# A change to a kernel

A Trainium2 kernel in raw Bass. Each change is traced through the code before it is run; then its result is given, and at the end why.

## The inputs

From the reference program:

~~~python
kernel_name = 'mk_flamingo_gated_d4_seqx_r8_97fbf6'
~~~

The reference program's inputs, by name, type and shape:

~~~text
x: float32 [2, 512, 128]
ctx_1024: float32 [2, 77, 128]
mask_1x1xSxS2_bk1: bool [1, 1, 512, 77]
mask_BxSx1_ik1: int32 [2, 512, 1]
g_xattn: float32 [4]
g_ffn: float32 [4]
L0_xattn_Wq: float32 [128, 128]
L0_xattn_Wk: float32 [128, 128]
L0_xattn_Wv: float32 [128, 128]
L0_xattn_Wp: float32 [128, 128]
L0_xattn_bp: float32 [128]
L0_xattn_lq1: float32 [4]
L0_xattn_lk1: float32 [4]
L0_xattn_lq2: float32 [4]
L0_xattn_lk2: float32 [4]
L0_xattn_subln_w: float32 [8]
L0_ffn_router_w: float32 [128, 8]
L0_ffn_w1: float32 [8, 128, 512]
L0_ffn_w2: float32 [8, 512, 128]
L1_xattn_Wq: float32 [128, 128]
L1_xattn_bq: float32 [128]
L1_xattn_Wk: float32 [128, 128]
L1_xattn_bk: float32 [128]
L1_xattn_Wv: float32 [128, 128]
L1_xattn_bv: float32 [128]
L1_xattn_Wo: float32 [128, 128]
L1_xattn_bo: float32 [128]
L1_ffn_W_r: float32 [128, 128]
L1_ffn_W_k: float32 [128, 128]
L1_ffn_W_v: float32 [128, 128]
L1_ffn_mu_r: float32 [128]
L1_ffn_mu_k: float32 [128]
L2_xattn_Wq: float32 [128, 128]
L2_xattn_bq: float32 [128]
L2_xattn_Wk: float32 [128, 128]
L2_xattn_bk: float32 [128]
L2_xattn_Wv: float32 [128, 128]
L2_xattn_bv: float32 [128]
L2_xattn_Wo: float32 [128, 128]
L2_xattn_bo: float32 [128]
L2_ffn_router_w: float32 [8, 128]
L2_ffn_router_bias: float32 [8]
L2_ffn_sw1: float32 [128, 256]
L2_ffn_sw3: float32 [128, 256]
L2_ffn_sw2: float32 [256, 128]
L2_ffn_ew1: float32 [8, 128, 128]
L2_ffn_ew2: float32 [8, 128, 128]
L3_xattn_Wq: float32 [128, 128]
L3_xattn_bq: float32 [128]
L3_xattn_Wk: float32 [128, 128]
L3_xattn_bk: float32 [128]
L3_xattn_Wv: float32 [128, 128]
L3_xattn_bv: float32 [128]
L3_xattn_Wo: float32 [128, 128]
L3_xattn_bo: float32 [128]
L3_ffn_mosa_router_w: float32 [128, 8]
L3_ffn_mosa_wqkv: float32 [128, 8, 192]
L3_ffn_mosa_wo: float32 [512, 128]
L3_ffn_dense_wqkv: float32 [128, 8, 192]
L3_ffn_dense_wo: float32 [512, 128]
~~~

## The kernel

This version passes the check below. Parts that the changes do not touch are left out, as marked.

~~~python
from contextlib import ExitStack
import numpy as np
import concourse.bass as bass
from concourse import mybir
F32 = mybir.dt.float32
I32 = mybir.dt.int32
U8 = mybir.dt.uint8
ALU = mybir.AluOpType
ACT = mybir.ActivationFunctionType
AX = mybir.AxisListType
D = 128
B = 2
# ... lines 13 to 15 left out
TB = T // 128
SK = 77
# ... lines 18 to 20 left out
EPS = 1e-5
# ... lines 22 to 24 left out
ATTN = [dict(layer=0, nsub=4, nh=8, qd=32, mrow=32, scale=0.5),
        dict(layer=2, nsub=2, nh=8, qd=64, mrow=64, scale=8 ** -0.5),
        dict(layer=3, nsub=2, nh=4, qd=64, mrow=64, scale=128 ** -0.5)]
# ... lines 28 to 33 stand in the diff
SEL = T // 8
FIRST_SPARSE = 4
SPARSE = [(0, "columns"), (0, "ranks")]
# ... lines 37 to 45 left out
def signals(c):
    units = B * c["nsub"]
    parts = units * len(c["chunks"])
    first = B if c["layer"] == 0 else 0
    return dict(q_zeroed=1, keys=1, k_placed=1, values=B, v_placed=B, query=B if c["layer"] == 0 else units, q_placed=units,
                k_built=units, scores=units * TB, max_taken=units * TB, max_rows=units, max_placed=units,
                shifted=parts, probs=parts, weighed=parts, p_masked=parts if c["layer"] == 2 else 0, o_taken=units,
                dens=B, recs=B, rec_bcast=B * c["nsub"] // 2, normed=first, att_raw=first, att_sq=first, rms_ms=first, rms_eps=first, rms_r=first,
                rms_wide=first, rms_bcast=first, att_done=B, projected=B, y_placed=B)
POOL_SET = dict(ones=11, iota=12, keep=14, mask3=15, slots=19, last=24)
def before(a, name):
    return sum(signals(c)[name] for c in ATTN[:a])
def columns(*widths):
    at, out = 0, {}
    for name, w in widths:
        out[name] = (at, at + w)
        at += w
    out["_"] = at
    return out
CONST = columns(("ident", 128), ("center", 128), ("tri", 128), ("ones", 128), ("mean", 1),
                ("head8", 16), ("head8mean", 16), ("block8", 128), ("firstw", 64), ("slot0", 64),
                ("slotid", 8), ("vmask8", 320), ("vmask16", 192), ("vone8", 40), ("vone16", 12),
                ("kmask4", 8), ("kmask8", 8), ("kmask16", 4))
CONST3 = columns(("causal", 128), ("ropec", 512), ("ropes", 512), ("tab", 256), ("iota64", 64))
COLS = columns(("g", 8), ("lq1", 4), ("lk1", 4), ("lq2", 4), ("lk2", 4), ("subln", 1), ("bp", 1),
               ("bo1", 1), ("bo2", 1), ("bo3", 1), ("bq1", 1), ("mur", 1), ("muk", 1),
               ("bq2", 2), ("bk2", 2), ("bq3", 2), ("bk3", 2), ("rbias", 64))
ROWS = columns(("bk1", 128), ("bv1", 128), ("bv2", 128), ("bv3", 128))
def constants():
    c = np.zeros((128, CONST["_"]), np.float32)
# ... lines 76 to 82 left out
    put("ones", np.ones((128, 128)))
    put("mean", np.full((128, 1), 1.0 / D))
# ... lines 85 to 122 left out
def build(nc, A, out):
    with ExitStack() as ctx:
        sems = {}
        def S(name):
            if name not in sems:
                sems[name] = ctx.enter_context(nc.semaphore(name))
            return sems[name]
        def sb(name, shape, dt=F32):
            return ctx.enter_context(nc.sbuf_tensor(name, shape, dt))
        PS = ctx.enter_context(nc.psum_tensor("PS", [128, 8, 512], F32))
# ... lines 133 to 137 left out
        ctxr = sb("ctxr", [128, B, 8 * SK])
        ctxf = ctxr[:].rearrange("p b k -> p (b k)")
        wa = sb("wa", [128, 4, 4, 128])
        wa0, wa1, wa2, wa3 = (wa[:, n] for n in range(4))
# ... lines 142 to 159 left out
        def C(name, p=128):
            lo, hi = CONST[name]
            return cst[0:p, lo:hi]
# ... lines 163 to 168 left out
        def R(name):
            lo, hi = ROWS[name]
            return rows[0:1, lo:hi]
# ... lines 172 to 176 left out
        mhalf = sb("mhalf", [128, 64])
# ... lines 178 to 181 left out
        kT = sb("kT", [64, 4, B * SK])
        keys = sb("keys", [128, 8 * 8 * SK])
        half_ = 4 * 8 * SK
        KA = [keys[:, :].rearrange("p (b s k) -> p b s k", b=B, s=4),
# ... lines 186 to 189 left out
        VA = [va8, va8, sb("va16", [128, B, 2, 3, 68])]
        PTB = sb("PTB", [128, 8, T])
        QA = PTB[:].rearrange("p (b s) t -> p b s t", b=B)
# ... lines 193 to 201 left out
        rms = sb("rms", [128, B, 64])
        rmsr = sb("rmsr", [128, B, TB, 16])
# ... lines 204 to 242 left out
        loads = [[("xT", x[:]), ("const", cst[:])],
# ... lines 244 to 249 left out
                 [("wa3", wa3), ("minus2", keys[64:68, half_:half_ + 16 * SK])],
                 [("const3", cst3[:]), ("wd", wd[:]), ("wod", wod[:]), ("wom", wom[:])],
                 [("wm", wm[:])]]
        lot = {name: n for n, group in enumerate(loads) for name, _ in group}
        @block.sync
        def _(sp):
            for n, group in enumerate(loads):
                if n == lot["wm"]:
                    sp.wait_ge(S("x_ready"), 2 * 6)
                if n == lot["minus1"]:
                    sp.wait_ge(S("x_ready"), 2)
                for name, dst in group:
                    if name == "minus0":
                        sp.wait_ge(S("pool_set"), 1)
                    shape, src = dst.shape, A[name]
                    if len(shape) == 3:
                        src = src.rearrange("p (a b) -> p a b", a=shape[1])
                    elif len(shape) == 4:
                        src = src.rearrange("p (a b c) -> p a b c", a=shape[1], b=shape[2])
                    sp.dma_start(dst, src).then_inc(S(f"loaded_{n}"), 16)
            for b in range(B):
                sp.wait_ge(S("x_ready"), 2 * 8 + b + 1 - 2)
                sp.dma_start(out[:, b * T:(b + 1) * T], x[:, b * T:(b + 1) * T]).then_inc(S("stored"), 16)
            sp.wait_ge(S("stored"), 16 * B)
        def arrived(eng, *names):
            for n in sorted({lot[name] for name in names}):
                eng.wait_ge(S(f"loaded_{n}"), 16 * len(loads[n]))
# ... lines 277 to 285 left out
        def _(pe):
            def mm(o, l, r, start=True, stop=True):
                return nc.tensor.matmul(o, l, r, start=start, stop=stop, skip_group_check=True)
            def layernorm(i):
                for b in range(B):
                    k = 2 * i + b + 1
                    if i == 0:
                        if b == 0:
                            arrived(pe, "xT", "const")
                    else:
                        pe.wait_ge(S("x_ready"), k - 2)
                    mm(PS[:, 2 * b, :], C("center"), xb[b]).then_inc(S("ln_centered"), 1)
                for b in range(B):
                    k = 2 * i + b + 1
                    pe.wait_ge(S("ln_act"), 2 * k - 1)
                    for t in range(TB):
                        last = mm(PS[:, 2 * b + 1, t:t + 1], sq[:, b, t * 128:(t + 1) * 128], C("mean"))
                    last.then_inc(S("ln_var"), 1)
                for b in range(B):
                    k = 2 * i + b + 1
                    pe.wait_ge(S("ln_rstd"), k)
                    for t in range(TB):
# ... lines 308 to 332 stand in the diff
                    pe.wait_ge(S("ln_h"), 2 * i + b + 1)
                    if a == 0:
                        mm(PS[:, 4 + b, :], w[:, 0, :], h[b]).then_inc(s_("query"), 1)
                    else:
                        if b == 1:
                            pe.wait_ge(s_("v_placed"), before(a, "v_placed") + 2)
                        for s in range(nsub):
                            mm(PS[0:qd, 4 + 2 * b + s, :], w[:, 0, s * qd:(s + 1) * qd], h[b]).then_inc(s_("query"), 1)
                units = [(b, s) for b in range(B) for s in range(nsub)]
                arrived(pe, f"minus{a}")
                pe.wait_ge(S("pool_set"), POOL_SET["ones"])
                pe.wait_ge(s_("q_zeroed"), before(a, "q_zeroed") + 1)
                def scores(u):
                    b, s = units[u]
                    if s == 0:
                        pe.wait_ge(s_("k_built"), before(a, "k_built") + nsub * (b + 1))
                        pe.wait_ge(s_("q_placed"), before(a, "q_placed") + nsub * (b + 1))
                    for t in range(TB):
# ... lines 351 to 353 left out
                        for j in range(c["rows"] // 308):
                            last = mm(PS[:, 2 * (n % 2) + j, 0:308], QA[:, b, s, t * 128:(t + 1) * 128],
                                      KA[a][:, b, s, j * 308:(j + 1) * 308])
                        last.then_inc(s_("scores"), 1)
                def maxima(u):
                    b, s = units[u]
                    pe.wait_ge(s_("max_taken"), before(a, "max_taken") + TB * (u + 1))
                    if u == 0:
                        pe.wait_ge(s_("q_placed"), before(a, "q_placed") + nsub * B)
                    for name, n in cleared(u):
                        pe.wait_ge(s_(name), before(a, name) + n)
                    for t in range(TB):
                        last = nc.tensor.transpose(PS[0:nh, 7, t * 128:(t + 1) * 128], mx[:, b, s, t, 0:nh], ident)
                    last.then_inc(s_("max_rows"), 1)
# ... lines 368 to 374 stand in the diff
                    nc_ = len(chunks)
                    pe.wait_ge(s_("max_placed"), before(a, "max_placed") + u + 1)
                    def pv(j):
                        g = u * nc_ + j
                        m = chunks[j][1]
# ... lines 380 to 382 left out
                        last = mm(PS[0:64 + nh, 6, :], VA[a][0:m, b, s % 2, j, :], PT[0:m, g % 4, :],
                                  start=(j == 0), stop=(j == nc_ - 1))
                        last.then_inc(s_("weighed"), 1)
                    for j, (c0, m) in enumerate(chunks):
# ... lines 387 to 389 left out
                        mm(PS[0:m, 4 + g % 2, :], KA[a][:, b, s, c0:c0 + m],
                           QA[:, b, s, :]).then_inc(s_("shifted"), 1)
# ... lines 392 to 396 left out
                            step()
                    pv(nc_ - 1)
# ... lines 399 to 404 stand in the diff
                        for s in range(nsub):
                            at = t * 32 + s * nh
                            last = nc.tensor.transpose(PS[:, 7, at:at + nh], den[0:nh, s, t * 128:(t + 1) * 128],
                                                       ident[0:nh, 0:nh])
                    last.then_inc(s_("dens"), 1)
                def spread(b, z):
                    if z == 0:
                        pe.wait_ge(s_("recs"), before(a, "recs") + b + 1)
# ... lines 413 to 422 left out
                def mean_squares(b):
                    pe.wait_ge(s_("att_sq"), before(a, "att_sq") + b + 1)
                    for t in range(TB):
                        last = mm(PS[:, 7, t * 16:(t + 1) * 16], sq[:, b, t * 128:(t + 1) * 128], C("head8mean"))
# ... lines 427 to 434 left out
                def project(b):
                    pe.wait_ge(s_("att_done"), before(a, "att_done") + b + 1)
                    mm(PS[:, 7, :], w[:, 3, :], att[:, b, :]).then_inc(s_("projected"), 1)
                def ending(b):
                    yield lambda: dens(b)
                    yield lambda: spread(b, 0)
# ... lines 441 to 446 stand in the diff
                def step():
                    if todo:
                        todo.pop(0)()
                scores(0)
                maxima(0)
                for u in range(len(units)):
# ... lines 453 to 456 left out
                    if units[u][1] == nsub - 1:
                        todo += ending(units[u][0])
                while todo:
                    step()
                pe.wait_ge(s_("y_placed"), before(a, "y_placed") + B)
            def moe():
                layernorm(1)
                arrived(pe, "rw0")
                for b in range(B):
                    pe.wait_ge(S("ln_h"), 2 + b + 1)
                    for t in range(TB):
                        n = b * TB + t
# ... lines 469 to 484 stand in the diff
                last.then_inc(S("moe_slots"), 1)
                for t in range(NT):
                    last = nc.tensor.transpose(PS[:, 6 + t // 4, (t % 4) * 128:(t % 4) * 128 + 128],
# ... lines 488 to 493 stand in the diff
                    if e >= 2:
                        pe.wait_ge(S("moe_gelu"), e - 1)
# ... lines 496 to 507 left out
                def combine(e):
# ... lines 509 to 515 left out
                for e in range(E):
                    if e + 1 < E:
                        up(e + 1)
                    if e >= 1:
                        combine(e - 1)
                    down(e)
                combine(E - 1)
            def linear():
                arrived(pe, "rows", "wa1")
                for b in range(B):
                    for j, bias in ((1, "bk1"), (2, "bv1")):
                        o = PS[0:SK, 4, (j - 1) * 256 + b * 128:(j - 1) * 256 + b * 128 + 128]
                        mm(o, ctxr[:, b, 0:SK], wa1[:, j, :], stop=False)
                        last = mm(o, C("ones", 1)[:, 0:SK], R(bias), start=False)
                last.then_inc(S("lin_kv"), 1)
                layernorm(2)
                pe.wait_ge(S("lin_kf"), 1)
                for b in range(B):
                    mm(PS[:, 5, b * 128:(b + 1) * 128], kf[:, b, :], vs[:, b, :])
                    last = mm(PS[:, 5, 256 + b * 16:256 + b * 16 + 16], kf[:, b, :], C("ones", SK)[:, 0:16])
# ... lines 536 to 605 left out
            def final_layer():
# ... lines 607 to 619 left out
                def values(n):
# ... lines 621 to 652 left out
                def weigh(u, k):
# ... lines 654 to 659 left out
                    at = hd // 2 * 192 + hd % 2 * 64
# ... lines 661 to 673 left out
                def sparse(b, s):
                    if s is None:
                        return
                    if (b, s) == (1, "gather"):
                        pe.wait_ge(S("x_ready"), 2 * 7 + 1)
# ... lines 679 to 741 left out
                for n in range(TB):
# ... lines 743 to 746 left out
                    values(n)
# ... lines 748 to 753 left out
                values(4)
                pe.wait_ge(S("sp_htok"), 2)
                values(5)
                scores(0)
                for n in (6, 7):
                    pe.wait_ge(S("d_v_placed"), n - 1)
                    values(n)
                pe.wait_ge(S("pool_set"), POOL_SET["slots"])
                maxima(0)
                for u in range(NU):
# ... lines 764 to 772 left out
                    if u == FIRST_SPARSE:
                        arrived(pe, "wm", "wod", "wom")
# ... lines 775 to 788 left out
                        spread(r - 1)
                    sparse(*slot(u, 2))
                pe.wait_ge(S("d_normed"), NU // 2 - 1)
# ... lines 792 to 804 stand in the diff
            A_ = nc.scalar.activation
            def layernorm(i):
                for b in range(B):
# ... lines 808 to 826 stand in the diff
                    for s in range(nsub):
                        if a == 0:
                            act.wait_ge(s_("query"), before(a, "query") + b + 1)
                            nc.scalar.copy(QA[0:qd, b, s, :],
                                           PS[s * qd:(s + 1) * qd, 4 + b, :]).then_inc(s_("q_placed"), 1)
                        else:
                            act.wait_ge(s_("query"), before(a, "query") + nsub * b + s + 1)
                            A_(QA[0:qd, b, s, :], PS[0:qd, 4 + 2 * b + s, :], ACT.Identity,
                               bias=V(qbias, qd, s)).then_inc(s_("q_placed"), 1)
                units = [(b, s) for b in range(B) for s in range(nsub)]
                chunks = c["chunks"]
                def place(u):
                    b, s = units[u]
                    act.wait_ge(s_("max_rows"), before(a, "max_rows") + u + 1)
                    nc.scalar.copy(QA[mr:mr + nh, b, s, :], PS[0:nh, 7, :]).then_inc(s_("max_placed"), 1)
# ... lines 842 to 847 stand in the diff
                todo = []
                def step():
                    if todo:
                        todo.pop(0)()
                nothing = lambda: None
                place(0)
                for u, (b, s) in enumerate(units):
                    for j, (c0, m) in enumerate(chunks):
                        g = u * len(chunks) + j
# ... lines 857 to 859 left out
                        A_(PT[0:m, g % 4, :], PS[0:m, 4 + g % 2, :], ACT.Exp,
                           scale=c["scale"]).then_inc(s_("probs"), 1)
# ... lines 862 to 864 left out
                            step()
                    if len(chunks) == 3:
# ... lines 867 to 873 stand in the diff
                    step()
            def moe():
                layernorm(1)
                for b in range(B):
                    act.wait_ge(S("moe_logits"), b + 1)
                    nc.scalar.copy(htok[:, b * TB:(b + 1) * TB, :],
# ... lines 880 to 885 stand in the diff
                act.wait_ge(S("moe_slots"), 2)
                for k in range(2):
                    nc.scalar.copy(gateb[:, k * 512:(k + 1) * 512], PS[:, 6 + k, :]).then_inc(S("moe_bcopied"), 1)
                for e in range(E):
# ... lines 890 to 892 left out
                    A_(hid[:, e % 2, :], PS[:, 4 + e % 2, :], ACT.Gelu_apprx_tanh).then_inc(S("moe_gelu"), 1)
            def linear():
                layernorm(2)
# ... lines 896 to 898 left out
                for b in range(B):
                    act.wait_ge(S("lin_proj"), b + 1)
                    act.wait_ge(S("lin_att"), b + 1)
                    A_(yb[:, b, :], PS[:, 6 + b, :], ACT.Identity, bias=V("bo1")).then_inc(S("lin_y"), 1)
            def rwkv():
                layernorm(3)
                for b in range(B):
                    act.wait_ge(S("mix_up"), 2 * b + 1)
                    A_(yb[:, b, :], PS[:, 4 + 2 * b, :], ACT.Sigmoid).then_inc(S("mix_act"), 1)
                    act.wait_ge(S("mix_up"), 2 * b + 2)
                    A_(PTB[:, b, :], PS[:, 5 + 2 * b, :], ACT.Relu).then_inc(S("mix_act"), 1)
            def experts():
                layernorm(5)
                act.wait_ge(S("ex_logits"), 1)
                A_(rt[:, 0, :], PS[:, 6, 0:64], ACT.Sigmoid).then_inc(S("ex_sig"), 1)
                for n in range(20):
# ... lines 915 to 922 left out
                    A_(PTB[:, 4 + n % 4, :], PS[:, 2 + n % 2, :],
                       ACT.Silu if n < 4 else ACT.Gelu).then_inc(S("ex_act"), 1)
            def final_layer():
                layernorm(7)
# ... lines 927 to 939 left out
                def values(n):
# ... lines 941 to 948 left out
                def sparse(b, s):
# ... lines 950 to 958 left out
                    elif s == "swapped":
                        act.wait_ge(S("sp_product"), made(b, s))
                        A_(sps[:, 0, :], PS[64:128, 7, 0:8], ACT.Exp, scale=-1.0).then_inc(S("sp_gate"), 1)
                    elif s == "scores":
                        act.wait_ge(S("sp_diff"), b + 1)
                        A_(spp, sdiff, ACT.Exp, scale=HP ** -0.5).then_inc(S("sp_p"), 1)
# ... lines 965 to 969 left out
                for n in range(TB):
                    values(n)
# ... lines 972 to 974 left out
                for n in range(TB, NT):
                    values(n)
                act.wait_ge(S("pool_set"), POOL_SET["slots"])
                max_row(0)
                for u in range(NU):
                    r, z = divmod(u, 2)
                    for k in range(4):
# ... lines 982 to 985 left out
                        A_(PTB[:, g % 4, k * 128:512], PS[:, 4 + g % 2, k * 128:512], ACT.Exp,
                           scale=HP ** -0.5).then_inc(S("d_probs"), 1)
# ... lines 988 to 1002 left out
                    sparse(*slot(u, 2))
            arrived(act, "cols")
# ... lines 1005 to 1017 stand in the diff
            link = Chain(dve, "dve_own")
            v = nc.vector
            def layernorm(i):
                for b in range(B):
                    dve.wait_ge(S("ln_var"), 2 * i + b + 1)
                    v.tensor_scalar(veps[:, b, :], PS[:, 2 * b + 1, 0:TB], EPS, None, ALU.add).then_inc(S("ln_veps"), 1)
                for b in range(B):
                    k = 2 * i + b + 1
                    dve.wait_ge(S("ln_bcast"), k)
                    dve.wait_ge(S("ln_act"), 2 * k)
                    v.tensor_tensor(h[b], xc[:, b, :], PS[:, 2 * b + 1, :], ALU.mult).then_inc(S("ln_h"), 1)
            def widen(dst, src, width):
                n = src.shape[2]
                return v.tensor_copy(dst.rearrange("p (t n w) -> p t n w", t=TB, n=n),
                                     src.unsqueeze(3).to_broadcast([128, TB, n, width]))
# ... lines 1033 to 1057 stand in the diff
                    b, s = units[u]
                    for t in range(TB):
                        n = TB * u + t
                        dve.wait_ge(s_("scores"), before(a, "scores") + n + 1)
                        nb = c["rows"] // 308
                        src = PS[:, 2 * (n % 2):2 * (n % 2) + nb, 0:308].rearrange("p j (h k) -> p j h k", k=SK)
                        if a == 1:
                            dst = sm[:, n % 2, :].rearrange("p (j h k) -> p j h k", j=2, k=SK)
                            for j in range(2):
                                ins = v.tensor_tensor(dst[:, j], src[:, j],
                                                      mbias[:, t, :].unsqueeze(1).to_broadcast([128, 4, SK]), ALU.add)
                            link(ins)
                            src = dst
                        v.tensor_reduce(mx[:, b, s, t, 0:nh].rearrange("p (j h) -> p j h", h=4), src, AX.X, ALU.max).then_inc(s_("max_taken"), 1)
                def take(u):
                    b, s = units[u]
                    for j, (c0, m) in enumerate(chunks):
                        if a == 1:
                            g = u * len(chunks) + j
# ... lines 1077 to 1081 left out
                    if len(chunks) == 3:
                        step()
                    dve.wait_ge(s_("weighed"), before(a, "weighed") + len(chunks) * (u + 1))
                    z = s % 2
                    v.tensor_copy(OT[64 * z:64 * z + 64, b, s // 2, :], PS[0:64, 6, :])
                    v.tensor_copy(den[0:nh, s, :], PS[64:64 + nh, 6, :]).then_inc(s_("o_taken"), 1)
                def reciprocals(b):
                    dve.wait_ge(s_("dens"), before(a, "dens") + b + 1)
                    link(v.reciprocal(rec[:, b, :, 0:nsub * nh],
                                      PS[:, 7, 0:128].rearrange("p (t n) -> p t n", t=TB)[:, :, 0:nsub * nh]))
                    for z in range(nsub // 2):
                        ins = widen(xc[:, z, :], rec[:, b, :, 2 * z * nh:2 * (z + 1) * nh], 64 // nh)
                    ins.then_inc(s_("recs"), 1)
                def normalise(b):
                    dve.wait_ge(s_("rec_bcast"), before(a, "rec_bcast") + nsub // 2 * b + 1)
# ... lines 1097 to 1101 left out
                def combine(b):
                    dve.wait_ge(s_("rec_bcast"), before(a, "rec_bcast") + 2 * b + 2)
                    link(v.tensor_tensor(OT[:, b, 1, :], OT[:, b, 1, :], PS[:, 7, :], ALU.mult))
                    v.scalar_tensor_tensor(att[:, b, :], OT[:, b, 1, :], small[:, 4:5], OT[:, b, 0, :],
# ... lines 1106 to 1112 stand in the diff
                    dve.wait_ge(s_("rms_bcast"), before(a, "rms_bcast") + b + 1)
                    v.scalar_tensor_tensor(att[:, b, :], att[:, b, :], small[:, 5:6], PS[:, 7, :], ALU.mult,
                                           ALU.mult).then_inc(s_("att_done"), 1)
                def add(b):
                    dve.wait_ge(s_("y_placed"), before(a, "y_placed") + b + 1)
                    if a == 2:
                        link(v.tensor_tensor(yb[:, b, :], yb[:, b, :], mask3f[:, b * T:(b + 1) * T], ALU.mult))
                    residual(b, layer)
                todo = []
                def step():
                    if todo:
                        todo.pop(0)()
                maxima(0)
                for u, (b, s) in enumerate(units):
                    if u + 1 < len(units):
                        maxima(u + 1)
# ... lines 1129 to 1135 stand in the diff
                    step()
            def first_max(vals, out_, tmp, m):
                v3 = lambda t: t.rearrange("p (t e) -> p t e", e=8)
                link(v.tensor_reduce(m, v3(vals), AX.X, ALU.max))
                link(v.tensor_tensor(v3(tmp), v3(vals), m.unsqueeze(2).to_broadcast([128, 8, 8]), ALU.is_equal))
                link(v.tensor_tensor(tmp, tmp, C("firstw"), ALU.mult))
                link(v.tensor_reduce(m, v3(tmp), AX.X, ALU.max))
                link(v.tensor_tensor(v3(out_), v3(tmp), m.unsqueeze(2).to_broadcast([128, 8, 8]), ALU.is_equal))
            v3 = lambda t: t.rearrange("p (t e) -> p t e", e=8)
            def moe():
                layernorm(1)
# ... lines 1147 to 1149 left out
                v.tensor_tensor(v3(rt[:, 1, :]), v3(rt[:, 0, :]), r8t[:, 0, :].unsqueeze(2).to_broadcast([128, 8, 8]),
# ... lines 1151 to 1161 left out
                link(v.reciprocal(r8t[:, 6, :], r8t[:, 7, :]))
# ... lines 1163 to 1165 left out
                link(v.tensor_tensor(rt[:, 7, :], C("slot0"), rt[:, 3, :], ALU.mult))
                link(v.tensor_reduce(r8t[:, 3, :], v3(rt[:, 7, :]), AX.X, ALU.add))
                link(v.tensor_scalar(r8t[:, 4, :], r8t[:, 2, :], float(CAP), 4096.0, ALU.is_gt, ALU.mult))
                link(v.tensor_tensor(r8t[:, 4, :], r8t[:, 4, :], r8t[:, 3, :], ALU.add))
                link(v.scalar_tensor_tensor(r8t[:, 5, :], r8t[:, 2, :], -1.0, r8t[:, 4, :], ALU.add, ALU.add))
                dve.wait_ge(S("pool_set"), POOL_SET["iota"])
# ... lines 1172 to 1182 stand in the diff
                        dve.wait_ge(S("moe_combined"), e - 1)
                    v.tensor_scalar(G[:, e % 2, :], destb[:], C("slotid")[:, e:e + 1], None,
                                    ALU.is_equal).then_inc(S("moe_GT"), 1)
# ... lines 1186 to 1191 left out
            def linear():
                dve.wait_ge(S("lin_kv"), 1)
                link(v.tensor_scalar(kf[:], PS[0:SK, 4, 0:256].rearrange("p (b f) -> p b f", b=B), 8 ** -0.5, 0.0,
                                     ALU.mult, ALU.max))
                link(v.tensor_scalar(kf[:], kf[:], 1e-6, None, ALU.add))
                v.tensor_copy(vs[:], PS[0:SK, 4, 256:512].rearrange("p (b f) -> p b f", b=B)).then_inc(S("lin_kf"), 1)
                layernorm(2)
                dve.wait_ge(S("lin_sum"), 1)
                v.tensor_tensor(kvm[:], PS[:, 5, 0:256].rearrange("p (b f) -> p b f", b=B),
                                C("block8").unsqueeze(1).to_broadcast([128, B, 128]), ALU.mult)
                v.tensor_tensor(ksh[:], PS[:, 5, 256:288].rearrange("p (b f) -> p b f", b=B),
                                C("head8").unsqueeze(1).to_broadcast([128, B, 16]), ALU.mult).then_inc(S("lin_kvm"), 1)
# ... lines 1204 to 1207 left out
                for b in range(B):
                    dve.wait_ge(S("lin_num"), b + 1)
                    link(v.tensor_scalar(rms[:, b, :], PS[:, 4 + b, 0:64], 1e-8, None, ALU.add))
                    link(v.reciprocal(rmsr[:, b, :, :], rms[:, b, :].rearrange("p (t n) -> p t n", t=TB)))
                    widen(xc[:, b, :], rmsr[:, b, :, :], 8).then_inc(S("lin_rec"), 1)
# ... lines 1213 to 1219 left out
            def rwkv():
                layernorm(3)
# ... lines 1222 to 1234 left out
            def experts():
                layernorm(5)
# ... lines 1237 to 1263 left out
                for b in range(B):
                    dve.wait_ge(S("ex_down"), 19 + b)
                    v.scalar_tensor_tensor(xb[b], PS[:, b, :], tg[:, 6:7], xb[b], ALU.mult,
                                           ALU.add).then_inc(S("x_ready"), 1)
            def final_layer():
# ... lines 1269 to 1284 left out
                def diagonal(u, k):
# ... lines 1286 to 1288 left out
                    v.scalar_tensor_tensor(blk, blk, BIG, C("tri"), ALU.min, ALU.mult).then_inc(S("d_masked"), 1)
# ... lines 1290 to 1307 left out
                def one_hots(b):
                    for t in range(TB):
                        at = t * 16 + b * 8
# ... lines 1311 to 1315 left out
                def sparse(b, s):
# ... lines 1317 to 1379 left out
                    elif s == "y":
                        dve.wait_ge(S("last_y"), b + 1)
                        v.scalar_tensor_tensor(xb[b], PS[:, 7, :], tg[:, 7:8], xb[b], ALU.mult,
                                               ALU.add).then_inc(S("x_ready"), 1)
# ... lines 1384 to 1388 left out
                v.tensor_tensor(first, first, C3("ropec", 0, 32).unsqueeze(1).to_broadcast([32, 2, T]),
# ... lines 1390 to 1421 left out
            arrived(dve, "cols", "const")
# ... lines 1423 to 1434 left out
            attention(0, 0, 0)
# ... lines 1436 to 1439 left out
            attention(1, 4, 2)
            experts()
            dve.wait_ge(S("pool_set"), POOL_SET["mask3"])
            attention(2, 6, 3)
            final_layer()
        @block.gpsimd
        def _(pool):
            g = nc.gpsimd
            def layernorm(i):
# ... lines 1449 to 1475 stand in the diff
                    qk, swapped = QK[r % 3][0:32], den4[:]
                    if r == 0:
                        qk, swapped = qk[:, 1:4:2, :], den4[:, 1:4:2, :]
                    pool.wait_ge(S("d_raw"), 4 * (r + 1))
                    g.tensor_tensor(qk, qk, C3("ropec", 0, 32).unsqueeze(1).to_broadcast([32, qk.shape[1], T]),
# ... lines 1481 to 1489 left out
                for ones in (keys[:, 0:6 * 768], mask3f[:, 0:768], ctxf[:, 0:768]):
                    g.memset(ones.rearrange("p (n d) -> p n d", d=192)[:, :, 64:128], 1.0).then_inc(S("pool_set"), 1)
# ... lines 1492 to 1494 left out
            g.memset(keys[:, :], 0.0).then_inc(S("pool_set"), 1)
            g.memset(mhalf[:], -0.5).then_inc(S("pool_set"), 1)
            g.memset(hp[:, :, 0:1], 0.0).then_inc(S("pool_set"), 1)
            pool.wait_ge(S("pool_set"), 3)
            arrived(pool, "const")
            for a, one, nh in ((0, "vone8", 8), (2, "vone16", 4)):
                for b in range(B):
# ... lines 1502 to 1511 stand in the diff
            g.tensor_scalar(mbias[:], maskq[:], NEG, None, ALU.mult).then_inc(S("pool_set"), 1)
# ... lines 1513 to 1525 stand in the diff
    A = {}
    A["xT"] = i["x"].reshape(N, D).T
    c = i["ctx_1024"].transpose(2, 0, 1)
    A["ctx"] = np.tile(c, (1, 1, 8)).reshape(D, -1)
    def pack(*ws):
        return np.concatenate([w for w in ws], 1)
    for l, o in ((0, "Wp"), (1, "Wo"), (2, "Wo"), (3, "Wo")):
        A[f"wa{l}"] = pack(*(i[f"L{l}_xattn_{n}"].T for n in ("Wq", "Wk", "Wv", o)))
# ... lines 1534 to 1554 left out
    cols = np.zeros((128, COLS["_"]), f)
# ... lines 1556 to 1562 left out
    for name, key in (("bp", "L0_xattn_bp"), ("bo1", "L1_xattn_bo"), ("bo2", "L2_xattn_bo"), ("bo3", "L3_xattn_bo"),
# ... lines 1564 to 1571 left out
    m = i["mask_1x1xSxS2_bk1"].reshape(T, SK)
    A["maskr"] = m.T[np.arange(5 * 128) % SK].reshape(5, 128, T).transpose(1, 0, 2).reshape(128, -1)
    A["maskq"] = m.reshape(TB, 128, SK).transpose(1, 0, 2).reshape(128, -1)
# ... lines 1575 to 1577 left out
def kernel(**inputs):
# ... lines 1579 to 1582 left out
    A = {k: nc.dram_tensor(k + "_dram", a.shape, mybir.dt.from_np(a.dtype), kind="ExternalInput").ap()
# ... lines 1584 to 1589 left out
~~~

## The check

Each version is built for the chip and then run in the instruction-level simulator with its race detector on. The run must end, and the outputs must be finite and agree with the reference within bounds. A version can fail by a data race, a semaphore race, a deadlock, NaN or inf, wrong values, a read of memory that it has not written, or a refusal by the build. The simulator fills memory that was never written with NaN and refuses most reads of bytes that still belong to an earlier tile.

## Change 1, to the kernel above

~~~diff
--- before.py
+++ after.py
@@ -28,6 +28,8 @@
 for _c in ATTN:
     _c["rows"] = _c["nh"] * SK
     _c["chunks"] = [(c, min(128, _c["rows"] - c)) for c in range(0, _c["rows"], 128)]
+KBANK = [4, 7, 6]
+VBANK = [(6, 6), (2, 4), (2, 3)]
 NHD = 8
 HP = 64
 ROT = 32
@@ -308,25 +310,31 @@
                         last = nc.tensor.transpose(PS[:, 2 * b + 1, t * 128:(t + 1) * 128],
                                                    rstd[:, b, t:t + 1].to_broadcast([128, 128]), ident)
                     last.then_inc(S("ln_bcast"), 1)
-            def attention(a, i, w, kbias):
+            def context(a, w, vbias):
+                c = ATTN[a]
+                nsub, qd, chunks = c["nsub"], c["qd"], c["chunks"]
+                s_ = lambda n: S("at_" + n)
+                arrived(pe, *(["ctx", "wa0"] if a == 0 else [f"wa{c['layer']}"]))
+                for s in range(nsub):
+                    last = mm(PS[0:qd, KBANK[a] + s // 2, (s % 2) * 154:(s % 2) * 154 + 154], w[:, 1, s * qd:(s + 1) * qd],
+                              ctxr[:, :, 0:SK])
+                last.then_inc(s_("keys"), 1)
+                for b in range(B):
+                    if b == 1 and a == 0:
+                        pe.wait_ge(s_("v_placed"), 1)
+                    for j, (c0, m) in enumerate(chunks):
+                        o = PS[0:m, VBANK[a][b] + j // 4, (j % 4) * 128:(j % 4) * 128 + 128]
+                        last = mm(o, ctxr[:, b, c0:c0 + m], w[:, 2, :], stop=not vbias)
+                        if vbias:
+                            last = mm(o, C("ones", 1)[:, 0:m], R(vbias), start=False)
+                    last.then_inc(s_("values"), 1)
+            def attention(a, i, w):
                 c = ATTN[a]
                 nsub, nh, qd, mr = c["nsub"], c["nh"], c["qd"], c["mrow"]
                 chunks = c["chunks"]
                 s_ = lambda n: S("at_" + n)
-                arrived(pe, *(["ctx", "wa0"] if a == 0 else [f"wa{c['layer']}"]))
-                for s in range(nsub):
-                    last = mm(PS[0:qd, 4 + s // 2, (s % 2) * 154:(s % 2) * 154 + 154], w[:, 1, s * qd:(s + 1) * qd],
-                              ctxr[:, :, 0:SK])
-                last.then_inc(s_("keys"), 1)
-                for b in range(B):
-                    if b == 1:
-                        pe.wait_ge(s_("v_placed"), before(a, "v_placed") + 1)
-                    for j, (c0, m) in enumerate(chunks):
-                        o = PS[0:m, 6 + j // 4, (j % 4) * 128:(j % 4) * 128 + 128]
-                        last = mm(o, ctxr[:, b, c0:c0 + m], w[:, 2, :], stop=not kbias)
-                        if kbias:
-                            last = mm(o, C("ones", 1)[:, 0:m], R(kbias), start=False)
-                    last.then_inc(s_("values"), 1)
+                if a == 0:
+                    context(0, w, None)
                 layernorm(i)
                 pe.wait_ge(s_("k_placed"), before(a, "k_placed") + 1)
                 for b in range(B):
@@ -368,7 +376,7 @@
                 def cleared(u):
                     if u in (0, 1) or u <= nsub:
                         return []
-                    return {(0, 5): [("recs", 1)], (0, 6): [("rms_eps", 1)], (0, 7): [("y_placed", 1)],
+                    return {(0, 5): [("recs", 1)], (0, 6): [("rms_eps", 1)], (0, 7): [("rms_eps", 1)],
                             (1, 3): [("recs", 1)], (2, 3): [("recs", 1)]}[a, u]
                 def weigh(u):
                     b, s = units[u]
@@ -399,6 +407,8 @@
                     if nc_ == 3:
                         step()
                 def dens(b):
+                    if b == 1:
+                        pe.wait_ge(s_("y_placed"), before(a, "y_placed") + 1)
                     pe.wait_ge(s_("o_taken"), before(a, "o_taken") + nsub * (b + 1))
                     pe.wait_ge(s_("max_placed"), before(a, "max_placed") + min(nsub * (b + 1) + 1, len(units)))
                     for t in range(TB):
@@ -441,6 +451,9 @@
                     if a == 0:
                         yield lambda: spread(b, 1)
                         yield lambda: mean_squares(b)
+                        if b == 0:
+                            for _ in range(3):
+                                yield lambda: None
                         yield lambda: rms_spread(b)
                     yield lambda: project(b)
                 todo, unit = [], [0]
@@ -469,16 +482,21 @@
                         nc.tensor.transpose(PS[:, 4 + b, t * 128:(t + 1) * 128], h[b][:, t * 128:(t + 1) * 128], ident)
                         last = mm(PS[:, 6, n * 8:n * 8 + 8], h[b][:, t * 128:(t + 1) * 128], rw0[:, 0:8])
                     last.then_inc(S("moe_logits"), 1)
+                pe.wait_ge(S("moe_htok"), 2)
+                context(1, wa2, "bv2")
+                pe.wait_ge(S("at_k_placed"), 2)
                 pe.wait_ge(S("moe_prefix"), 1)
                 mm(PS[:, 7, 0:64], C("tri"), rt[:, 3, :], stop=False)
                 mm(PS[:, 7, 0:64], C("ones"), rt[:, 4, :], start=False).then_inc(S("moe_cum"), 1)
-                pe.wait_ge(S("moe_htok"), 2)
                 for t in range(NT):
                     pe.wait_ge(S("moe_G"), t + 1)
                     for k in range(2):
                         last = mm(PS[:, k, :], htok[:, t, :], G[:, t % 2, k * 512:(k + 1) * 512],
                                   start=(t == 0), stop=(t == NT - 1))
                     last.then_inc(S("moe_gathered"), 1)
+                pe.wait_ge(S("at_v_placed"), 4)
+                context(2, wa3, "bv3")
+                pe.wait_ge(S("at_k_placed"), 3)
                 for t in range(NT):
                     last = nc.tensor.transpose(PS[:, 4 + t // 4, (t % 4) * 128:(t % 4) * 128 + 128],
                                                r8t[:, 5, t:t + 1].to_broadcast([128, 128]), ident)
@@ -488,6 +506,7 @@
                                                r8t[:, 6, t:t + 1].to_broadcast([128, 128]), ident)
                 last.then_inc(S("moe_slots"), 1)
                 arrived(pe, "w1", "w2")
+                pe.wait_ge(S("at_v_placed"), 6)
                 pe.wait_ge(S("moe_ein"), 2)
                 pe.wait_ge(S("moe_bcopied"), 4)
                 def up(e):
@@ -792,13 +811,13 @@
                 dens(NU // 2 - 1)
                 spread(NU // 2 - 1)
                 sparse(1, "y")
-            attention(0, 0, wa0, None)
+            attention(0, 0, wa0)
             moe()
             linear()
             rwkv()
-            attention(1, 4, wa2, "bv2")
+            attention(1, 4, wa2)
             experts()
-            attention(2, 6, wa3, "bv3")
+            attention(2, 6, wa3)
             final_layer()
         @block.scalar
         def _(act):
@@ -808,19 +827,27 @@
                     act.wait_ge(S("ln_centered"), 2 * i + b + 1)
                     A_(sq[:, b, :], PS[:, 2 * b, :], ACT.Square).then_inc(S("ln_act"), 1)
                     nc.scalar.copy(xc[:, b, :], PS[:, 2 * b, :]).then_inc(S("ln_act"), 1)
-            def attention(a, i, kbias, obias, kfunc, qbias):
+            def context(a, kbias, kfunc):
                 c = ATTN[a]
-                nsub, nh, qd, mr = c["nsub"], c["nh"], c["qd"], c["mrow"]
+                nsub, qd = c["nsub"], c["qd"]
                 s_ = lambda n: S("at_" + n)
                 act.wait_ge(s_("keys"), before(a, "keys") + 1)
+                if a > 0:
+                    act.wait_ge(s_("k_built"), before(a, "k_built"))
                 for s in range(nsub):
-                    src = PS[0:qd, 4 + s // 2, (s % 2) * 154:(s % 2) * 154 + 154]
+                    src = PS[0:qd, KBANK[a] + s // 2, (s % 2) * 154:(s % 2) * 154 + 154]
                     dst = kT[0:qd, s, :]
                     if a > 0:
                         last = A_(dst, src, kfunc, bias=V(kbias, qd, s))
                     else:
                         last = nc.scalar.copy(dst, src)
                 last.then_inc(s_("k_placed"), 1)
+            def attention(a, i, obias, qbias):
+                c = ATTN[a]
+                nsub, nh, qd, mr = c["nsub"], c["nh"], c["qd"], c["mrow"]
+                s_ = lambda n: S("at_" + n)
+                if a == 0:
+                    context(0, None, None)
                 layernorm(i)
                 act.wait_ge(s_("q_zeroed"), before(a, "q_zeroed") + 1)
                 for b in range(B):
@@ -842,6 +869,11 @@
                 def square(b):
                     act.wait_ge(s_("att_raw"), before(a, "att_raw") + b + 1)
                     A_(sq[:, b, :], att[:, b, :], ACT.Square).then_inc(s_("att_sq"), 1)
+                def root(b):
+                    if b == 1:
+                        act.wait_ge(s_("rms_eps"), 2)
+                        A_(rmsr[:, b, :, :], rms[:, b, :].rearrange("p (t n) -> p t n", t=TB),
+                           ACT.Sqrt).then_inc(s_("rms_r"), 1)
                 def project(b):
                     act.wait_ge(s_("projected"), before(a, "projected") + b + 1)
                     A_(yb[:, b, :], PS[:, 7, :], ACT.Identity, bias=V(obias)).then_inc(s_("y_placed"), 1)
@@ -867,7 +899,8 @@
                         step()
                     if s == nsub - 1:
                         if a == 0:
-                            todo += [nothing, nothing, lambda b=b: square(b), nothing, nothing, lambda b=b: project(b)]
+                            todo += [nothing, nothing, lambda b=b: square(b), lambda b=b: root(b)]
+                            todo += [nothing] * (4 if b == 0 else 1) + [lambda b=b: project(b)]
                         else:
                             todo += [nothing, nothing, lambda b=b: project(b)]
                 while todo:
@@ -880,6 +913,8 @@
                                    PS[:, 4 + b, :].rearrange("p (t f) -> p t f", t=TB)).then_inc(S("moe_htok"), 1)
                 act.wait_ge(S("moe_diff"), 1)
                 A_(rt[:, 2, :], rt[:, 1, :], ACT.Exp).then_inc(S("moe_exp"), 1)
+                context(1, "bk2", ACT.Identity)
+                context(2, "bk3", ACT.Tanh)
                 act.wait_ge(S("moe_slots"), 1)
                 for k in range(2):
                     nc.scalar.copy(destb[:, k * 512:(k + 1) * 512], PS[:, 4 + k, :]).then_inc(S("moe_bcopied"), 1)
@@ -1005,13 +1040,13 @@
             A_(tg[:], V("g"), ACT.Tanh).then_inc(S("gates"), 1)
             act.wait_ge(S("lam_dots"), 2)
             A_(small[:, 2:4], small[:, 0:2], ACT.Exp).then_inc(S("gates"), 1)
-            attention(0, 0, None, "bp", None, None)
+            attention(0, 0, "bp", None)
             moe()
             linear()
             rwkv()
-            attention(1, 4, "bk2", "bo2", ACT.Identity, "bq2")
+            attention(1, 4, "bo2", "bq2")
             experts()
-            attention(2, 6, "bk3", "bo3", ACT.Tanh, "bq3")
+            attention(2, 6, "bo3", "bq3")
             final_layer()
         @block.vector
         def _(dve):
@@ -1033,25 +1068,31 @@
             def residual(b, gate):
                 v.scalar_tensor_tensor(xb[b], yb[:, b, :], tg[:, gate:gate + 1], xb[b], ALU.mult,
                                        ALU.add).then_inc(S("x_ready"), 1)
+            def context(a):
+                c = ATTN[a]
+                nh, chunks = c["nh"], c["chunks"]
+                s_ = lambda n: S("at_" + n)
+                vm = C("vmask8" if nh == 8 else "vmask16").rearrange("p (c f) -> p c f", f=64)
+                full = [j for j, (_, m) in enumerate(chunks) if m == 128]
+                for b in range(B):
+                    dve.wait_ge(s_("values"), before(a, "values") + b + 1)
+                    for z in range(2):
+                        n = len(full)
+                        v.tensor_tensor(VA[a][:, b, z, 0:n, 0:64],
+                                        PS[:, VBANK[a][b], 0:n * 128].rearrange("p (c f) -> p c f", f=128)[:, :, z * 64:z * 64 + 64],
+                                        vm[:, 0:n, :], ALU.mult)
+                        m = chunks[-1][1]
+                        at = (n % 4) * 128 + z * 64
+                        last = v.tensor_tensor(VA[a][0:m, b, z, n, 0:64], PS[0:m, VBANK[a][b] + n // 4, at:at + 64], vm[0:m, n, :],
+                                               ALU.mult)
+                    last.then_inc(s_("v_placed"), 1)
             def attention(a, i, layer):
                 c = ATTN[a]
                 nsub, nh, qd = c["nsub"], c["nh"], c["qd"]
                 chunks = c["chunks"]
                 s_ = lambda n: S("at_" + n)
-                vm = C("vmask8" if nh == 8 else "vmask16").rearrange("p (c f) -> p c f", f=64)
-                full = [j for j, (_, m) in enumerate(chunks) if m == 128]
-                for b in range(B):
-                    dve.wait_ge(s_("values"), before(a, "values") + b + 1)
-                    for z in range(2):
-                        n = len(full)
-                        v.tensor_tensor(VA[a][:, b, z, 0:n, 0:64],
-                                        PS[:, 6, 0:n * 128].rearrange("p (c f) -> p c f", f=128)[:, :, z * 64:z * 64 + 64],
-                                        vm[:, 0:n, :], ALU.mult)
-                        m = chunks[-1][1]
-                        at = (n % 4) * 128 + z * 64
-                        last = v.tensor_tensor(VA[a][0:m, b, z, n, 0:64], PS[0:m, 6 + n // 4, at:at + 64], vm[0:m, n, :],
-                                               ALU.mult)
-                    last.then_inc(s_("v_placed"), 1)
+                if a == 0:
+                    context(0)
                 layernorm(i)
                 units = [(b, s) for b in range(B) for s in range(nsub)]
                 def maxima(u):
@@ -1106,7 +1147,12 @@
                                            ALU.mult, ALU.add).then_inc(s_("att_raw"), 1)
                 def root(b):
                     dve.wait_ge(s_("rms_ms"), before(a, "rms_ms") + b + 1)
-                    v.tensor_scalar(rms[:, b, :], PS[:, 7, 0:64], EPS, None, ALU.add).then_inc(s_("rms_eps"), 1)
+                    if b == 0:
+                        v.tensor_scalar(rms[:, b, :], PS[:, 7, 0:64], EPS, None, ALU.add).then_inc(s_("rms_eps"), 1)
+                    else:
+                        link(v.tensor_scalar(rms[:, b, :], PS[:, 7, 0:64], EPS, None, ALU.add))
+                        v.reciprocal(rms[:, b, :], rms[:, b, :]).then_inc(s_("rms_eps"), 1)
+                def repeat(b):
                     dve.wait_ge(s_("rms_r"), before(a, "rms_r") + b + 1)
                     widen(xc[:, 0, :], rmsr[:, b, :, :], 8).then_inc(s_("rms_wide"), 1)
                 def scale(b):
@@ -1129,7 +1175,9 @@
                     take(u)
                     if s == nsub - 1:
                         if a == 0:
-                            todo += [lambda f=f, b=b: f(b) for f in (reciprocals, normalise, combine, root, scale, add)]
+                            idle = [lambda b: None] * 2 if b == 0 else []
+                            todo += [lambda f=f, b=b: f(b) for f in
+                                     [reciprocals, normalise, combine, root] + idle + [repeat, scale, add]]
                         else:
                             todo += [lambda f=f, b=b: f(b) for f in (reciprocals, normalise, add)]
                 while todo:
@@ -1172,11 +1220,14 @@
                 for t in range(NT):
                     if t >= 2:
                         dve.wait_ge(S("moe_gathered"), t - 1)
+                    if t == 2:
+                        context(1)
                     v.tensor_scalar(G[:, t % 2, :], pool_iota[:], r8t[:, 5, t:t + 1], None,
                                     ALU.is_equal).then_inc(S("moe_G"), 1)
                 dve.wait_ge(S("moe_gathered"), NT)
                 for k in range(2):
                     v.tensor_copy(ein[:, k * 512:(k + 1) * 512], PS[:, k, :]).then_inc(S("moe_ein"), 1)
+                context(2)
                 dve.wait_ge(S("moe_bcopied"), 4)
                 for e in range(E):
                     if e >= 2:
@@ -1449,27 +1500,22 @@
                 for b in range(B):
                     pool.wait_ge(S("ln_veps"), 2 * i + b + 1)
                     g.tensor_tensor(rstd[:, b, :], veps[:, b, :], mhalf[:, 0:TB], ALU.pow).then_inc(S("ln_rstd"), 1)
-            def attention(a, i):
+            def zero_queries(a):
                 c = ATTN[a]
-                nsub, nh, qd, mr = c["nsub"], c["nh"], c["qd"], c["mrow"]
-                s_ = lambda n: S("at_" + n)
-                pool.wait_ge(s_("k_placed"), before(a, "k_placed") + 1)
-                if a == 1:
-                    arrived(pool, "minus1")
-                g.memset(QA if a == 0 else QA[mr:128, :, 0:nsub], 0.0).then_inc(s_("q_zeroed"), 1)
-                pool.wait_ge(s_("q_zeroed"), before(a, "q_zeroed") + 1)
+                if a > 0:
+                    pool.wait_ge(S("ln_rstd"), 4 if a == 1 else 12)
+                g.memset(QA if a == 0 else QA[c["mrow"]:128, :, 0:c["nsub"]], 0.0).then_inc(S("at_q_zeroed"), 1)
+                pool.wait_ge(S("at_q_zeroed"), a + 1)
+            def build(a, b):
+                c = ATTN[a]
+                qd = c["qd"]
                 km = C({0: "kmask4", 1: "kmask8", 2: "kmask16"}[a], qd)
-                for b in range(B):
-                    for s in range(nsub):
-                        g.tensor_tensor(KA[a][0:qd, b, s, :].rearrange("p (n k) -> p n k", k=SK),
-                                        kT[0:qd, s, b * SK:(b + 1) * SK].unsqueeze(1).to_broadcast([qd, nh, SK]),
-                                        km.unsqueeze(2).to_broadcast([qd, nh, SK]), ALU.mult).then_inc(s_("k_built"), 1)
-                layernorm(i)
-                if a == 0:
-                    for b in range(B):
-                        pool.wait_ge(s_("rms_eps"), before(a, "rms_eps") + b + 1)
-                        g.tensor_tensor(rmsr[:, b, :, :], rms[:, b, :].rearrange("p (t n) -> p t n", t=TB),
-                                        mhalf[:].rearrange("p (t n) -> p t n", t=TB), ALU.pow).then_inc(s_("rms_r"), 1)
+                if b == 0:
+                    pool.wait_ge(S("at_k_placed"), before(a, "k_placed") + 1)
+                for s in range(c["nsub"]):
+                    g.tensor_tensor(KA[a][0:qd, b, s, :].rearrange("p (n k) -> p n k", k=SK),
+                                    kT[0:qd, s, b * SK:(b + 1) * SK].unsqueeze(1).to_broadcast([qd, c["nh"], SK]),
+                                    km.unsqueeze(2).to_broadcast([qd, c["nh"], SK]), ALU.mult).then_inc(S("at_k_built"), 1)
             def final_layer():
                 layernorm(7)
                 def rope(r):
@@ -1502,10 +1548,21 @@
                     for z in range(2):
                         last = g.tensor_copy(VA[a][:, b, z, :, 64:64 + nh], C(one).rearrange("p (c n) -> p c n", n=nh))
                         last.then_inc(S("pool_set"), 1)
-            attention(0, 0)
+            zero_queries(0)
+            build(0, 0)
+            layernorm(0)
+            build(0, 1)
+            pool.wait_ge(S("at_rms_eps"), 1)
+            g.tensor_tensor(rmsr[:, 0, :, :], rms[:, 0, :].rearrange("p (t n) -> p t n", t=TB),
+                            mhalf[:].rearrange("p (t n) -> p t n", t=TB), ALU.pow).then_inc(S("at_rms_r"), 1)
             g.iota(pool_iota[:], [[1, 1024]], base=0, channel_multiplier=0,
                    allow_small_or_imprecise_dtypes=True).then_inc(S("pool_set"), 1)
             layernorm(1)
+            arrived(pool, "minus1")
+            zero_queries(1)
+            for a in (1, 2):
+                for b in range(B):
+                    build(a, b)
             arrived(pool, "maskr", "maskq", "mask3")
             pool.wait_ge(S("moe_down"), E)
             g.tensor_scalar(keep, maskr[:], -1.0, 1.0, ALU.mult, ALU.add).then_inc(S("pool_set"), 1)
@@ -1513,13 +1570,14 @@
             g.tensor_copy(mask3f[:], mask3).then_inc(S("pool_set"), 1)
             layernorm(2)
             layernorm(3)
-            attention(1, 4)
+            layernorm(4)
             layernorm(5)
+            zero_queries(2)
             pool.wait_ge(S("ln_rstd"), 2 * 6)
             for q in range(2):
                 g.memset(QK[q][64:128, 0:2, :], 0.0).then_inc(S("pool_set"), 1)
                 g.memset(QK[q][64:128, 2:4, :], -1.0).then_inc(S("pool_set"), 1)
-            attention(2, 6)
+            layernorm(6)
             final_layer()
 def layout(i):
     f = np.float32
~~~

### Trace

1. Hunks in order.
- Tables `KBANK = [4, 7, 6]`, `VBANK = [(6, 6), (2, 4), (2, 3)]` are new.
- PE: `context(a, w, vbias)` is split from `attention`; `cleared` (0,7) becomes `rms_eps`; `dens(1)` waits `y_placed`; three idle items are added for b=0; `moe` calls `context(1)` and `context(2)`, with waits on `at_k_placed` 2 and 3, `at_v_placed` 4 and 6.
- ACT: `context`, `root(1)` with Sqrt, a longer todo, contexts inside `moe`.
- DVE: `context`, `root`/`repeat` split, a reciprocal for b=1, idle items, `context(1)` at t=2, `context(2)` after `ein`.
- Pool: `zero_queries(a)`, `build(a, b)`; attention's pool work is moved: queries 1 and keys 1, 2 into the moe phase, queries 2 right after `layernorm(5)`.

2. PE `context(1)` banks. Keys go to bank 7, columns 0:308. Values of b=0 go to banks 2 and 3 (616 rows, 5 chunks), b=1 to banks 4 and 5. Banks 2 and 3 held layernorm data, whose readers precede `ln_h` 4, and PE has waited for that. Banks 4 and 5 held the htok transposes, closed by `pe.wait_ge(S("moe_htok"), 2)`. Bank 7 was last read by attention 0's project, closed through `x_ready`. The next bank 7 write is `moe_cum`, after `at_k_placed` 2. Each chunk finishes its bias matmul before the next chunk's start flag clears the bank's bits, so accumulation survives.

3. `context(2)`: keys in bank 6, values in banks 2 and 3 (3 chunks each). Logits in 6 are consumed before `moe_prefix`. Banks 2 and 3 are free by `at_v_placed` 4 (2 from a=0, 2 from a=1). Slot transposes over 4 to 7 follow `at_k_placed` 3, and the expert outputs follow `at_v_placed` 6.

4. Can moe deadlock? ACT `context(1)` waits keys 2 and k_built 8, which pool reaches by `build(0, 1)`. Pool then does iota, `layernorm(1)`, minus1 (the sync queue needs only `x_ready` 2), `zero_queries(1)`, `build(1, ...)` on k_placed 2, giving k_built 12. ACT `context(2)` waits exactly 12 and keys 3. PE issues keys 3 after `at_v_placed` 4, which DVE gives at t=2 after `moe_gathered` 1. PE had G 1 and 2 already, from t=0 and 1. DVE's `context(2)` waits values 5 and 6, issued before PE blocks on k_placed 3. No cycle.

5. kT is reused by a=2 while `build(1)` may read it? ACT's wait on k_built 12 closes that. minus1 and minus2 occupy rows from 64; builds write rows 0:64. KA[1] and KA[2] views are left out; minus2's offset `half_` with width 16*SK suggests disjoint halves.

6. Two engines increment `at_rms_r`: pool for b=0, ACT for b=1. Can ACT's increment meet DVE's wait for 1? ACT waits `rms_eps` 2, which DVE issues in `root(1)`, after `repeat(0)` has already passed its wait on 1. Ordered. The DVE read-after-write inside `root(1)` goes through `link`.

7. Todo shift. b=0 project moves from item 6 to item 9 on PE (three idles), on ACT (2 nothings, square, root, 4 nothings, project = 9), and DVE `add` from 6 to 9 (two idles plus `repeat`). The step sites inside the unit loops are partly left out, but all three engines shift by the same three items. Bank 7 for maxima(7) then follows `mean_squares(0)`, cleared by `rms_eps` 1, if a unit runs three steps, which the old `cleared` table fits. `dens(1)` has its own `y_placed` wait.

8. `zero_queries(1)`: `g.memset(QA[64:128, :, 0:2], 0.0)` after `ln_rstd` 4. QA is a view of PTB with slot 4b+s, so it touches slots 0, 1, 4, 5. Attention 0's reads ended before `x_ready` 2, which `ln_rstd` 4 implies. Later `rwkv` on ACT writes `PTB[:, b, :]`, slots 0 and 1 on all 128 partitions. Pool waits q_zeroed 2 before going on to `layernorm(2)` and `(3)`, and rwkv's ACT work depends on those, so this pair is ordered. The zeros are lost, though. Does that alter values? Rows 64:72 of KA[1] hold the minus rows, so first scores become S-g per head and query; the maximum taken becomes max-g, and `place` then overwrites rows 64:72. The exponent shifts by g times scale, and normalisation cancels it for moderate g. Rows above 72 meet zero key rows. Likely harmless numerically.

9. `zero_queries(2)`: pool runs `layernorm(5)`, waits `ln_rstd` 12 (its own count: 2*6), then memsets `QA[64:128, :, 0:2]`, again slots 0, 1, 4, 5. What else uses PTB now? `experts` on ACT, after the same layernorm 5: `A_(PTB[:, 4 + n % 4, :], PS[:, 2 + n % 2, :], ...)`. Trip n=0 writes slot 4, n=1 slot 5, n=4 slot 4 again, n=19 slot 7; all 128 partitions, so partitions 64:128 of slots 4 and 5 overlap the memset.

10. Is there an order? Experts can start once `ln_rstd` 12 is up: PE transposes, DVE makes h, PE multiplies, ACT writes. The memset is issued after that same increment and announces itself only on `at_q_zeroed` 3. The waits on that value are pool's own, and PE's and ACT's in attention 2, after experts. In the version before, pool waited for `k_placed` of a=2, which ACT gave after experts; the removed block took that wait away. Lines 915 to 922 are left out, but they belong to code that formerly ran before q_zeroed 3 existed, so they cannot wait for it. A wait there on `pool_set` 16 or more would order it; the printed consumers of `POOL_SET["slots"]` stand only in the final layer.

11. Consequence: two different engines write PTB slots 4 and 5, partitions 64:128, with no semaphore between them. The memset also covers slots 0 and 1, and PE's down matmuls also read those slots while the memset may run. The Trainium skill says engines are independent and unsynchronized access to the same memory is a hazard. If the memset landed late it would also zero half an expert's hidden state.

12. Weighing: moe's new bank traffic closes, the todo shift looks consistent, and the lost zeros mostly cancel. The pool memset against the ACT expert activations on PTB is unordered on every schedule the printed lines allow. The forecast is a data race in experts, with a small remainder for a hidden ordering wait.

Verdict before the run: it fails with a data race (chance of passing: 14 in 100).

### Result

The version failed with a data race.

~~~text
RaceCondition: Single-core race (core 0)
WRITE(PTB) without proper synchronization with prior op WRITE(PTB) which is Pool instruction #52, but this WRITE is only synchronized with Pool instructions through #51.
Prior Instruction I-4580 :  PL Memset wait:S[ln_rstd]>=12 out=[dt.float32@PTB_set+262144:[[4096, 64], [2048, 2], [1, 1024]]] mode=Const constant=0  update:S[at_q_zeroed]++1
Current Instruction I-2723 : ACT Activation wait:S[ex_up]>=1 out=[dt.float32@PTB_set+2048:[[4096, 128], [1, 512]]] in=[dt.float32@PS_set+1024:[[4096, 128], [1, 512]], 0, 1, 0] func=ActivationFunctionType.Silu  update:S[ex_act]++1
~~~

## Trying a fix

Steps 9 to 11 of the trace found this fault: the message pairs Pool's Memset I-4580, released by `ln_rstd` 12, with ACT's Silu I-2723 on `PTB`, ordered only through Pool #51. A repair must zero after experts. Step 8's zeros for attention 1, lost to `rwkv`, are the same misplacement and move too.

~~~diff
--- before.py
+++ after.py
@@ -1504,5 +1504,5 @@
                 c = ATTN[a]
                 if a > 0:
-                    pool.wait_ge(S("ln_rstd"), 4 if a == 1 else 12)
+                    pool.wait_ge(S("ln_rstd"), 10 if a == 1 else 14)
                 g.memset(QA if a == 0 else QA[c["mrow"]:128, :, 0:c["nsub"]], 0.0).then_inc(S("at_q_zeroed"), 1)
                 pool.wait_ge(S("at_q_zeroed"), a + 1)
@@ -1560,5 +1560,4 @@
             layernorm(1)
             arrived(pool, "minus1")
-            zero_queries(1)
             for a in (1, 2):
                 for b in range(B):
@@ -1572,6 +1571,6 @@
             layernorm(3)
             layernorm(4)
+            zero_queries(1)
             layernorm(5)
-            zero_queries(2)
             pool.wait_ge(S("ln_rstd"), 2 * 6)
             for q in range(2):
@@ -1579,4 +1578,5 @@
                 g.memset(QK[q][64:128, 2:4, :], -1.0).then_inc(S("pool_set"), 1)
             layernorm(6)
+            zero_queries(2)
             final_layer()
 def layout(i):
~~~

`ln_rstd` 14 follows `x_ready` 12 and so the last expert product; `ln_rstd` 10 follows `x_ready` 8, after `rwkv`. PE and ACT wait for `q_zeroed` only after their own layernorms, so no cycle arises, and the counts stay 2 and 3. The early key builds keep their order through `k_placed`. What remains is a left-out user of `keys` in experts or a later fault that the race hid. Chance of passing: 84 in 100.

The patched version failed with a data race.

~~~text
RaceCondition: Serialization hazard (Pool instruction with Q7 core 0 writing SBUF partitions 64-79 then Pool instruction with Q7 core 4 writing SBUF partitions 64-79): the earlier instruction is Pool instruction #55 and engine Pool is only synchronized with Pool instructions through #51 when the current instruction issues; two Q7 cores both reading, or both writing, the same 16 SBUF partitions at the same time can corrupt data and hang the Pool engine (seen on trn2 hardware). Make the Pool engine wait for the earlier instruction's completion before it issues the current one.
Earlier instruction:
I-4583 :  PL Memset out=[dt.float32@wmoe_set+527360:[[8192, 64], [1, 1024]]] mode=Const constant=3212836864  update:S[pool_set]++1
Current instruction:
[cut]
~~~

### A second try, on top of the first

The first race is gone, and another that it hid now shows. Pool #55, I-4583, has constant 3212836864, the bits of -1.0: it is the last of the four `QK` memsets. Its operand starts at partition 64, so core 0 writes partitions 64-79. The message is cut before the current instruction; by the code that is the first `layernorm(6)` operation, whose operands start at partition 0, so core 4 serves 64-79. Pool is synchronised with itself only through #51. The change replaced `attention(2, 6)` by `layernorm(6)` there and so removed Pool's own wait on `q_zeroed` between them. A repair must wait for all four memsets: `mask3=15` plus four gives `slots=19`. The two moved `zero_queries` calls already wait on `ln_rstd` before and on `q_zeroed` after.

~~~diff
--- before.py
+++ after.py
@@ -1577,4 +1577,5 @@
                 g.memset(QK[q][64:128, 0:2, :], 0.0).then_inc(S("pool_set"), 1)
                 g.memset(QK[q][64:128, 2:4, :], -1.0).then_inc(S("pool_set"), 1)
+            pool.wait_ge(S("pool_set"), POOL_SET["slots"])
             layernorm(6)
             zero_queries(2)
~~~

The wait needs only Pool's own 19 increments, all issued before it, so it cannot deadlock, and it completes #52 to #55 before `layernorm(6)` is issued. The switch back to start 64 in `zero_queries(2)` follows `ln_rstd` 14, and the final layer follows `q_zeroed` 3. The risk left is a later fault in attention 2 or in left-out final-layer lines. Chance of passing: 86 in 100.

The patched version passed the check.

The run confirms that nothing unordered remains for the check; the patched version was not run on a chip. The patch cures both races and keeps the early contexts and key builds. It gives up the early zeroing of both query sets. Moving `zero_queries(1)` restores zeros that `rwkv` overwrote, but no run tested that move alone. That all 19 `pool_set` increments are Pool's own and come before the wait rests partly on left-out lines.

## Why change 1 failed

The rule for the first race is the message's own: a write must be ordered after the prior write to the same bytes. Before the change, Pool's wait for the third `k_placed`, which ACT gave after the experts, supplied that order.

The second race has another rule. Program order on Pool does not order its Q7 cores against each other. Where two operations start at different partitions, different cores can serve the same 16 partitions. If both cores write them, or both read them, Pool must wait for the earlier operation's completion before it issues the later one. Before the change, the memset in `attention(2, 6)` also started at partition 64, and Pool's wait on its `q_zeroed` stood ahead of the operations that start at partition 0.

Both hazards are real on a chip. The Trainium skill's architecture overview says that engines synchronize only through semaphores, and a late memset would erase expert activations. Two cores on the same 16 partitions are a real hazard on trn2 as well. Neither timing was run on one.

The trace in hindsight. The forecast of a data race in experts was right. Steps 9 and 10 hold and decided it: the memset of slots 0, 1, 4 and 5 against ACT's expert writes, and the removed `k_placed` wait.

Step 11's "PE's down matmuls also read those slots" and "half an expert's hidden state" rest on left-out lines. So do step 3's "Logits in 6 are consumed before `moe_prefix`", step 5's disjoint halves and step 7's step sites.

The result shows no wait hidden in the omitted experts lines, which was step 12's remaining doubt. A second fault stood in the change as well: step 9 followed Pool past `layernorm(5)` but not from the `QK` memsets into `layernorm(6)`. The patched version passed with the moe contexts and the shifted todo lists unchanged, which bears out steps 2 to 7 for the check. Step 8's lost zeros play no part in the patched version, which no longer loses them.

To carry over. When a clear of a shared buffer is moved earlier, list every user of its bytes between the new place and the old one. Check that each is ordered before or after the clear, and that no write to bytes whose zeros are still needed comes after it. Here `ln_rstd` 12 marked the start of the experts, while `x_ready` 12 marks their end. Check also what the old place ordered: a removed wait may have separated two Pool operations that start at different partitions.
